# A change to a kernel

A Trainium2 kernel in Tile for eight cores. Each change is traced through the code before it is run; then its result is given, and at the end why.

## The kernel

This version passes the check below. Parts that the changes do not touch are left out, as marked.

~~~python
import math
from contextlib import ExitStack
from concourse import mybir
BF = mybir.dt.bfloat16
F32 = mybir.dt.float32
I32 = mybir.dt.int32
ALU = mybir.AluOpType
ACTF = mybir.ActivationFunctionType
AX = mybir.AxisListType
def input_shard_spec():
    return {"x": (("core_a", "core_b", "hbm"), None, None)}
def kernel(tc, ins, outs):
    nc = tc.nc
    out = outs[0]
    GROUPS = [list(range(8))]
    DT = 1.0 / 8.0
    EPS = 1e-5
    S128 = math.sqrt(128.0)
    V, A, P, TE = nc.vector, nc.scalar, nc.gpsimd, nc.tensor
    mm = nc.tensor.matmul
    GATE = [2, 0, 1, 3]
    with ExitStack() as es:
        sb = es.enter_context(tc.sbuf_pool(name="sb", bufs=1))
        wk = es.enter_context(tc.sbuf_pool(name="wk", bufs=2))
        pp = es.enter_context(tc.psum_pool(name="pp", bufs=1))
        es.enter_context(tc.manual_schedule())
        cnt = [0]
        def T(shape, dt, name):
            return sb.tile(shape, dt, name=name)
        def PS(bank, shape=(128, 512), dt=F32):
            cnt[0] += 1
            return pp.tile(list(shape), dt, name="ps%d" % cnt[0], offset=2048 * bank)
        A_sb = T([128, 4, 512], BF, "A_sb")
        xr = T([128, 2, 4, 128], BF, "xr")
        nv1 = T([128, 4, 10], BF, "nv1")
        nv2 = T([10, 512], BF, "nv2")
        W0 = T([128, 7, 128], BF, "W0")
# ... lines 38 to 41 left out
        Wihn = T([128, 4, 4, 128], BF, "Wihn")
        Whhn = T([128, 3, 4, 128], BF, "Whhn")
        w3 = T([128, 128], BF, "w3")
        fc = T([128, 128], BF, "fc")
        alp = T([128, 4], BF, "alp")
        b8 = T([128, 4, 128], BF, "b8")
# ... lines 48 to 56 left out
        idn = T([128, 128], BF, "idn")
        ones = T([128, 128], BF, "ones")
        nones = T([128, 1], BF, "nones")
        E4 = T([128, 4, 512], BF, "E4")
        V.memset(idn[:], 0.0)
        onesw = T([128, 512], BF, "onesw")
        V.memset(ones[:], 1.0)
        V.memset(onesw[:], 1.0)
        V.memset(E4[:], 0.0)
        V.memset(nones[:], -1.0)
        V.memset(b8[:], 0.0)
        P.affine_select(out=idn[:], in_=idn[:], compare_op=ALU.not_equal, fill=1.0, base=0,
                        pattern=[[-1, 128]], channel_multiplier=1)
        Cm = T([128, 128], BF, "Cm")
        P.tensor_scalar(Cm[:], idn[:], -1.0 / 128.0, None, ALU.add)
        P.affine_select(out=E4[:], in_=E4[:], compare_op=ALU.not_equal, fill=1.0, base=0,
                        pattern=[[1, 4], [-1, 512]], channel_multiplier=4)
        def col(name, j, n=1):
            nc.sync.dma_start(out=cols[:, j:j + n], in_=ins[name][:].rearrange("(c p) -> p c", p=128))
# ... lines 76 to 96 left out
        bg0c, bg1c, d3c, fcbc = cols[:, 7:8], cols[:, 8:9], cols[:, 9:10], cols[:, 10:11]
        def bc(ap, n=128):
            return ap.to_broadcast([128, n])
        def rep4(ap, k=4):
            return ap.unsqueeze(1).to_broadcast([ap.shape[0], k, 128])
        def rb(ap):
            return ap.unsqueeze(2).to_broadcast([128, ap.shape[1], 128])
        def warm(bank, n, w=512):
            p = PS(bank)
            for _ in range(n):
                mm(p[:, 0:w], lhsT=ones[:], rhs=onesw[:, 0:w], start=True, stop=True)
        warm(7, 4)
        nv1T = T([10, 4, 128], BF, "nv1T")
# ... lines 110 to 112 left out
        V.tensor_copy(out=nv1T[:], in_=p[0:10])
        mx = T([128, 4], F32, "mx")
        nmx = T([128, 4], F32, "nmx")
        ssum = T([128, 4], F32, "ssum")
        zs = []
# ... lines 118 to 124 left out
        def expo(t):
            e = wk.tile([128, 512], BF, name="e")
            A.activation(e[:], zs[t][:], ACTF.Exp, bias=nmx[:, t:t + 1], accum_out=ssum[:, t:t + 1])
        AT = T([128, 4, 512], BF, "AT")
        pA = [PS(b, (128, 4, 128), BF) for b in (5, 6, 7, 0)]
        for t in range(4):
            for u in range(4):
                TE.transpose(pA[u][:, t, :], A_sb[:, t, u::4], idn[:])
        def evA(eng, u):
            eng(out=AT[:, u, :].rearrange("q (p t) -> q t p", t=4), in_=pA[u][:])
        expo(0)
# ... lines 136 to 142 left out
        xT = T([128, 2, 512], BF, "xT")
# ... lines 144 to 147 left out
        A.copy(out=xT[:, 0, :].rearrange("q (p t) -> q t p", t=4), in_=p[:, 0])
        pxT = p
        def bcast(cl, name, bank, eng):
            p = PS(bank)
            for t in range(4):
                mm(p[:], lhsT=bc(cl[:, t:t + 1]), rhs=E4[:, t, :], start=(t == 0), stop=(t == 3))
            r = T([128, 512], BF, name)
            eng(out=r[:], in_=p[:])
            return r
        wt = T([128, 5, 128], F32, "wt")
        P.tensor_add(out=wt[:, 0, :], in0=W0[:, 0, :], in1=idn[:])
        P.tensor_add(out=wt[:, 1:3, :], in0=W0[:, 1:3, :], in1=W0[:, 3:5, :])
        P.tensor_copy(out=wt[:, 3:5, :], in_=W0[:, 5:7, :])
        dj = T([128, 4, 128], BF, "dj")
        for t in range(4):
            P.tensor_mul(out=dj[:, t, :], in0=A_sb[:, t, t::4], in1=idn[:])
        wm = T([128, 5], F32, "wm")
        V.tensor_reduce(out=wm[:], in_=wt[:], op=ALU.add, axis=AX.X)
        V.tensor_scalar(wm[:], wm[:], -1.0 / 128.0, None, ALU.mult)
        Wc = T([128, 5, 128], BF, "Wc")
        P.tensor_tensor(out=Wc[:], in0=wt[:], in1=rb(wm[:]), op=ALU.add)
        AE = T([128, 4, 512], BF, "AE")
        for u in range(4):
            P.tensor_add(out=AE[:, u, :], in0=AT[:, u, :], in1=E4[:, u, :])
        rs = T([128, 4], F32, "rs")
        V.reciprocal(rs[:], ssum[:])
        a4 = T([128, 4], BF, "a4")
        V.tensor_mul(out=a4[:], in0=ssum[:], in1=rs[:])
        V.tensor_copy(out=xT[:, 1, :].rearrange("q (p t) -> q t p", t=4), in_=pxT[:, 1])
        s_bc = T([128, 512], BF, "s_bc")
# ... lines 178 to 180 left out
        A.copy(out=s_bc[:], in_=p[:])
        pd = PS(4, (128, 4))
# ... lines 183 to 188 left out
        a_bc = bcast(a4, "a_bc", 3, A.copy)
        lnd = T([128, 4], F32, "lnd")
        dinv = T([128, 4], F32, "dinv")
        dinvb = T([128, 4], BF, "dinvb")
# ... lines 193 to 195 left out
        scl = T([128, 4, 2, 512], BF, "scl")
        for b in range(2):
            V.tensor_mul(out=scl[:, 0, b], in0=xT[:, b], in1=s_bc[:])
            V.tensor_mul(out=scl[:, 1, b], in0=scl[:, 0, b], in1=s_bc[:])
            V.tensor_mul(out=scl[:, 2, b], in0=xT[:, b], in1=a_bc[:])
            V.tensor_mul(out=scl[:, 3, b], in0=scl[:, 2, b], in1=a_bc[:])
        WihT = T([128, 4, 4, 128], BF, "WihT")
        WhhT = T([128, 3, 4, 128], BF, "WhhT")
        idf = T([128, 128], F32, "idf")
        wTf = T([128, 2, 128], F32, "wTf")
        dcl = T([128, 1], F32, "dcl")
        idc = T([128, 128], F32, "idc")
        M1 = T([128, 128], F32, "M1")
        M2 = T([128, 128], F32, "M2")
        M4 = T([128, 128], F32, "M4")
        Q = T([128, 9, 128], F32, "Q")
        fcf = T([128, 128], F32, "fcf")
        fcbf = T([128, 1], F32, "fcbf")
        ImM = T([128, 128], F32, "ImM")
        S = T([128, 8, 128], F32, "S")
        Fb = T([128, 9, 128], F32, "Fb")
        G = T([128, 9, 128], BF, "G")
        bin9 = T([128, 9], F32, "bin9")
        bef = T([128, 9, 128], F32, "bef")
        bet = T([128, 9, 128], BF, "bet")
        ind = T([128, 4, 256], BF, "ind")
        icol = T([128, 4], BF, "icol")
        Dg0 = T([128, 128], BF, "Dg0")
        ale = T([128, 4], F32, "ale")
        alcb = T([128, 4], BF, "alcb")
        PT = T([128, 4, 512], BF, "PT")
        tmpP = T([128, 4, 512], BF, "tmpP")
        CB = [float(math.comb(8, a)) for a in range(9)]
        def f_tr(W, D, q, bank, eng):
            p = PS(bank, (128, 4, 128), BF)
            for s in range(4):
                TE.transpose(p[:, s, :], W[:, q, GATE[s], :], idn[:])
            eng(out=D[:, q], in_=p[:])
        def f_c0():
            P.tensor_copy(out=idf[:], in_=idn[:])
            P.tensor_scalar(idc[:], idf[:], 1.0 - DT, None, ALU.mult)
            P.tensor_scalar(Q[:, 0, :], idf[:], -1.0 / 128.0, None, ALU.add)
            P.tensor_scalar(S[:, 7, :], Q[:, 0, :], DT, None, ALU.mult)
            P.tensor_copy(out=fcf[:], in_=fc[:])
            P.tensor_scalar(dcl[:], d3c, 0.0, 1.0, ALU.max, ALU.min)
            for a in range(9):
                P.memset(bin9[:, a:a + 1], CB[a])
        def f_m1():
            p = PS(1, (128, 128), BF)
            TE.transpose(p[:], w3[:], idn[:])
            A.copy(out=wTf[:, 0, :], in_=p[:])
            A.mul(wTf[:, 1, :], p[:], dcl[:, 0:1])
        def f_m2():
            p = PS(2, (128, 128))
            mm(p[:], lhsT=wTf[:, 1, :], rhs=wTf[:, 0, :], start=True, stop=True)
            V.scalar_tensor_tensor(out=M1[:], in0=p[:], scalar=DT, in1=idc[:], op0=ALU.mult, op1=ALU.add)
            P.tensor_sub(out=ImM[:], in0=idf[:], in1=M1[:])
            P.tensor_copy(out=fcbf[:], in_=fcbc)
        def f_a():
            p = PS(3, (128, 2, 128))
            mm(p[:, 0, :], lhsT=M1[:], rhs=Q[:, 0, :], start=True, stop=True, skip_group_check=True)
            mm(p[:, 1, :], lhsT=M1[:], rhs=M1[:], start=True, stop=True, skip_group_check=True)
            A.copy(out=Q[:, 1, :], in_=p[:, 0, :])
            A.copy(out=M2[:], in_=p[:, 1, :])
        def f_b():
            p = PS(5, (128, 3, 128))
            mm(p[:, 0:2, :], lhsT=M2[:], rhs=Q[:, 0:2, :], start=True, stop=True, skip_group_check=True)
            mm(p[:, 2, :], lhsT=M2[:], rhs=M2[:], start=True, stop=True, skip_group_check=True)
            A.copy(out=Q[:, 2:4, :], in_=p[:, 0:2, :])
            A.copy(out=M4[:], in_=p[:, 2, :])
        def f_c():
            p = PS(5, (128, 4, 128))
            mm(p[:], lhsT=M4[:], rhs=Q[:, 0:4, :], start=True, stop=True)
            A.copy(out=Q[:, 4:8, :], in_=p[:])
        def f_d():
            p = PS(6, (128, 128))
            mm(p[:], lhsT=M4[:], rhs=Q[:, 4, :], start=True, stop=True)
            V.tensor_copy(out=Q[:, 8, :], in_=p[:])
        def f_S(a, bank):
            p = PS(bank, (128, 128))
            mm(p[:], lhsT=ImM[:], rhs=S[:, a, :], start=True, stop=True)
            V.scalar_tensor_tensor(out=S[:, a - 1, :], in0=Q[:, 8 - a, :], scalar=DT * CB[a], in1=p[:],
                                   op0=ALU.mult, op1=ALU.add)
            if a == 1:
                P.tensor_add(out=S[:, 0, :], in0=S[:, 0, :], in1=Q[:, 0, :])
        def f_F(i, bank, eng):
            p = PS(bank, (128, 3, 128))
            mm(p[:], lhsT=fcf[:], rhs=Q[:, 3 * i:3 * i + 3, :], start=True, stop=True)
            eng(out=Fb[:, 3 * i:3 * i + 3, :], in_=p[:])
        def f_G(a):
            if a == 8:
                P.tensor_copy(out=G[:, 8, :], in_=Fb[:, 0, :])
            else:
                P.tensor_scalar(Fb[:, 8 - a, :], Fb[:, 8 - a, :], CB[a], None, ALU.mult)
                P.tensor_add(out=G[:, a, :], in0=Fb[:, 8 - a, :], in1=S[:, a, :])
        def f_B(i, bank, eng):
            p = PS(bank, (128, 3, 128))
            mm(p[:], lhsT=bc(fcbf[:]), rhs=Q[:, 3 * i:3 * i + 3, :], start=True, stop=True)
            eng(out=bef[:, 3 * i:3 * i + 3, :], in_=p[:])
            P.tensor_tensor(out=bet[:, 3 * i:3 * i + 3, :], in0=bef[:, 3 * i:3 * i + 3, :],
                            in1=rb(bin9[:, 3 * i:3 * i + 3]), op=ALU.mult)
        def f_al():
            A.activation(ale[:], alp[:], ACTF.Exp, scale=-1.0)
            V.tensor_scalar(ale[:], ale[:], 1.0, None, ALU.add)
            V.reciprocal(ale[:], ale[:])
            V.tensor_scalar(alcb[:], ale[:], 0.5 * DT, None, ALU.mult)
        def f_ind():
            P.tensor_add(out=icol[:], in0=idn[:, 0:4], in1=idn[:, 4:8])
            for s in range(4):
                P.tensor_copy(out=ind[:, s, :], in_=bc(icol[:, GATE[s]:GATE[s] + 1], 256))
            P.tensor_mul(out=Dg0[:], in0=idn[:], in1=bc(bg0c))
        def f_PT(u):
            P.tensor_sub(out=tmpP[:, u, :], in0=AT[:, u, :], in1=E4[:, u, :])
            P.tensor_mul(out=PT[:, u, :], in0=tmpP[:, u, :], in1=al_bc[:])
        x1 = T([128, 2, 4, 128], BF, "x1")
        x1d = T([128, 2, 4, 128], BF, "x1d")
        pl0 = [PS(5, (128, 4, 128)), PS(6, (128, 4, 128))]
        for b in range(2):
            mm(pl0[b][:], lhsT=bc(b0c), rhs=rep4(Cm[:]), start=True, stop=False, skip_group_check=True)
        def l0mm(b, ks):
            for k in ks:
                for t in range(4):
                    src = xT[:, b, t::4] if k == 0 else scl[:, k - 1, b, t::4]
                    mm(pl0[b][:, t, :], lhsT=src, rhs=Wc[:, k, :], start=False, stop=(t == 3 and k == 4),
                       skip_group_check=True)
# ... lines 321 to 323 left out
        di_bc = bcast(dinvb, "di_bc", 7, A.copy)
        AH = T([128, 4, 512], BF, "AH")
        for u in range(4):
            P.tensor_mul(out=AH[:, u, :], in0=AE[:, u, :], in1=di_bc[:])
        l0mm(0, (3, 4))
        l0mm(1, (1, 2, 3, 4))
# ... lines 330 to 334 left out
        f_c0()
        def sumsq(p, n, eng, name):
            if eng is A:
                ss = T([128, n], F32, "ss" + name)
                for t in range(n):
                    j2 = wk.tile([128, 128], BF, name="j2a")
                    A.activation(j2[:], p[:, t, :], ACTF.Square, accum_out=ss[:, t:t + 1])
                return ss[:], 1.0 / 128.0
            st = T([128, n, 6], F32, "st" + name)
            mv = T([128, n, 2], F32, "mv" + name)
            for t in range(n):
                V.bn_stats(out=st[:, t, :], in_=p[:, t, :])
            for t in range(n):
                V.bn_aggr(out=mv[:, t, :], in_=st[:, t, :])
            return mv[:, :, 1], 1.0
        def rstd_act(r, ss, scale, n, name):
            l = wk.tile([128, n], F32, name="ln" + name)
            A.activation(l[:], ss, ACTF.Ln, scale=scale, bias=EPS)
            A.activation(r, l[:], ACTF.Exp, scale=-0.5)
        r0 = [T([128, 4], F32, "rl0_%d" % b) for b in range(2)]
# ... lines 355 to 360 left out
        A.copy(out=W12T[:], in_=pW12[:])
        f_m1()
        f_m2()
        f_a()
        warm(1, 3)
# ... lines 366 to 369 left out
        agT = T([128, 2, 512], BF, "agT")
        pag = [PS(7), PS(0)]
        for b in range(2):
            for u in range(4):
                mm(pag[b][:], lhsT=x1d[:, b, u, :], rhs=AH[:, u, :], start=(u == 0), stop=(u == 3))
            A.copy(out=agT[:, b, :], in_=pag[b][:])
        h1p = {}
        st1 = T([128, 2, 2, 6], F32, "st1")
        for b in range(2):
            for c in range(2):
                p = PS(1 + 2 * b + c)
# ... lines 381 to 383 left out
        for c in range(2):
            V.bn_aggr(out=snd1[:, c, 1:3], in_=st1[:, c, :, :])
        for b in range(2):
            for t in range(4):
                A.mul(x1[:, b, t, :], pl0[b][:, t, :], r0[b][:, t:t + 1])
        def send(snd, n, name):
            rcv = T([128, 8, n, 3], F32, name)
            with tc.collective(replica_groups=GROUPS, shared_outs=[rcv[:]], sems=1) as cc:
                inc = cc.remote_dma_broadcast_einops(rcv[:].rearrange("p r c k -> p r (c k)"),
                                                     snd[:].rearrange("p c k -> p (c k)"),
                                                     remote_sem=cc.sems[0], repeat="R p f -> S p R f")
                cc.wait_inc(cc.sems[0], inc, acquire=[rcv[:]])
            return rcv
        def bn_scale(rcv, n, gam, bet, name):
            mv = T([128, n, 2], F32, name + "mv")
            for c in range(n):
                V.bn_aggr(out=mv[:, c, :], in_=rcv[:, :, c, :])
            rstd = T([128, n], F32, name + "r")
            l = T([128, n], F32, name + "l")
            A.activation(l[:], mv[:, :, 1], ACTF.Ln, bias=EPS)
            A.activation(rstd[:], l[:], ACTF.Exp, scale=-0.5)
            sc = T([128, n], F32, name + "sc")
            nsc = T([128, n], F32, name + "nsc")
            sh = T([128, n], F32, name + "sh")
            V.scalar_tensor_tensor(out=nsc[:], in0=rstd[:], scalar=-1.0, in1=gam, op0=ALU.mult, op1=ALU.mult)
            V.tensor_mul(out=sc[:], in0=rstd[:], in1=gam)
            for c in range(n):
                V.scalar_tensor_tensor(out=sh[:, c:c + 1], in0=mv[:, c, 0:1], scalar=nsc[:, c:c + 1],
                                       in1=bet[:, c:c + 1], op0=ALU.mult, op1=ALU.add)
            return sc, sh
        rcv1 = send(snd1, 2, "rcv1")
        f_S(7, 0)
        f_b()
        f_tr(Wihn, WihT, 0, 6, A.copy)
        f_tr(Wihn, WihT, 1, 7, A.copy)
        f_c()
        warm(0, 2)
# ... lines 421 to 435 left out
        V.bn_aggr(out=snd2[:, 0, 1:3], in_=st2[:])
        rcv2 = send(snd2, 1, "rcv2")
        px2 = [PS(1, (128, 4, 128)), PS(2, (128, 4, 128))]
        for b in range(2):
            mm(px2[b][:], lhsT=idn[:], rhs=x1[:, b], start=True, stop=False, skip_group_check=True)
        f_ind()
        f_d()
        f_F(0, 3, V.tensor_copy)
        f_F(1, 4, V.tensor_copy)
        f_F(2, 5, V.tensor_copy)
        sc2, sh2 = bn_scale(rcv2, 1, g2c, be2c, "e2")
        SC = T([128, 128], BF, "SC")
        DC = T([128, 128], BF, "DC")
        V.tensor_scalar(SC[:], Cm[:], sc2[:, 0:1], None, ALU.mult)
        V.tensor_scalar(DC[:], Cm[:], sh2[:, 0:1], None, ALU.mult)
        f_al()
        for b in range(2):
            f_tr(Wihn, WihT, 2 + b, 6 + b, V.tensor_copy)
        warm(0, 2)
# ... lines 455 to 460 left out
        ssx = [sumsq(px2[0], 4, A, "x2"), sumsq(px2[1], 4, V, "x2")]
# ... lines 462 to 464 left out
        hT = T([128, 2, 512], BF, "hT")
# ... lines 466 to 468 left out
        pa = [PS(0), PS(3)]
# ... lines 470 to 473 left out
        f_S(6, 5)
        f_S(5, 6)
        pb = [PS(4), PS(7)]
# ... lines 477 to 480 left out
        al_bc = bcast(alcb, "al_bc", 5, V.tensor_copy)
        f_S(4, 6)
        pc = [PS(1, (128, 4, 128)), PS(2, (128, 4, 128))]
# ... lines 484 to 488 left out
        f_S(3, 5)
        for q in range(3):
            f_tr(Whhn, WhhT, q, 6, V.tensor_copy)
        A.preload_act_table_set("sigmoid_and_others")
        pe = [PS(0), PS(3)]
# ... lines 494 to 500 left out
        f_S(2, 5)
        f_S(1, 6)
        for u in range(4):
            f_PT(u)
        for a in range(8, -1, -1):
            f_G(a)
        HB = T([128, 2, 512], BF, "HB")
# ... lines 508 to 517 left out
        NU = len(units[0])
        def pre(b, i):
            if i >= NU:
                return
            u = units[b][i]
            n, q, k = u["n"], u["q"], u["k"]
            if n == 128:
                g = PS(2 * b + i % 2, (128, 4, 128))
            else:
                g = PS(2 * (2 * b + i % 2), (128, 4, 256))
            u["g"] = g
            if n == 128:
                mm(g[:], lhsT=b8[:, q, :], rhs=ind[:, :, 0:n], start=True, stop=False, skip_group_check=True)
            else:
                mm(g[:, 0:2, 0:n], lhsT=b8[:, q, :], rhs=ind[:, 0:2, 0:n], start=True, stop=False,
                   skip_group_check=True)
                s = 3 if k == 0 else 2
                mm(g[:, s:4, 0:n], lhsT=b8[:, q, :], rhs=ind[:, s:4, 0:n], start=True, stop=False,
                   skip_group_check=True)
            if k > 0:
                for j in range(4):
                    mm(g[:, j, 0:n], lhsT=WihT[:, q, j, :], rhs=u["x"], start=False, stop=False, skip_group_check=True)
        def rec(b, i):
            u = units[b][i]
            g, n, q, k = u["g"], u["n"], u["q"], u["k"]
            for j in ((0, 1, 2, 3) if k else (0, 1, 3)):
                if k:
                    mm(g[:, j, 0:n], lhsT=WhhT[:, q - 1, j, :], rhs=units[b][i - 1]["h"], start=False,
                       stop=True, skip_group_check=True)
                else:
                    mm(g[:, j, 0:n], lhsT=WihT[:, q, j, :], rhs=u["x"], start=False, stop=True, skip_group_check=True)
        def gates(b, i):
            u = units[b][i]
            g, n, k = u["g"], u["n"], u["k"]
            gt = wk.tile([128, 256], BF, name="gt%d" % b)
            sg = wk.tile([128, 3, 256], BF, name="sg%d" % b)
            u["sg"] = sg
            A.activation(gt[:, 0:n], g[:, 0, 0:n], ACTF.Tanh)
            e = 3 if k else 2
            A.activation(sg[:, 0:e - 1, 0:n], g[:, 1:e, 0:n], ACTF.Sigmoid)
            c = wk.tile([128, 256], BF, name="c%d" % b)
            u["c"] = c
            if k:
                fcv = wk.tile([128, 256], BF, name="fc%d" % b)
                V.tensor_mul(out=c[:, 0:n], in0=sg[:, 0, 0:n], in1=gt[:, 0:n])
                V.tensor_mul(out=fcv[:, 0:n], in0=sg[:, 1, 0:n], in1=units[b][i - 1]["c"][:, 0:n])
                V.tensor_add(out=c[:, 0:n], in0=c[:, 0:n], in1=fcv[:, 0:n])
            else:
                V.tensor_mul(out=c[:, 0:n], in0=sg[:, 0, 0:n], in1=gt[:, 0:n])
        def outp(b, i):
            u = units[b][i]
            g, n = u["g"], u["n"]
            sg = u["sg"]
            A.activation(sg[:, 2, 0:n], g[:, 3, 0:n], ACTF.Sigmoid)
            tcn = wk.tile([128, 256], BF, name="tc%d" % b)
            A.activation(tcn[:, 0:n], u["c"][:, 0:n], ACTF.Tanh)
            if u["last"]:
                V.tensor_mul(out=u["dst"], in0=sg[:, 2, 0:n], in1=tcn[:, 0:n])
            else:
                h = wk.tile([128, 256], BF, name="h%d" % b)
                V.tensor_mul(out=h[:, 0:n], in0=sg[:, 2, 0:n], in1=tcn[:, 0:n])
                u["h"] = h[:, 0:n]
        x3 = T([128, 2, 4, 128], BF, "x3")
        x3T = T([128, 2, 4, 128], BF, "x3T")
        mh = T([128, 8], F32, "mh")
        P.memset(mh[:], -0.5)
        st3 = T([128, 2, 4, 6], F32, "st3")
        mv3 = T([128, 2, 4, 2], F32, "mv3")
        ve3 = T([128, 2, 4], F32, "ve3")
        r3 = T([128, 2, 4], F32, "r3")
        p3 = {}
        def l_mm(b, ts, bank):
            p3[b, ts] = PS(bank, (128, len(ts), 128))
            for i, t in enumerate(ts):
                p = p3[b, ts][:, i, :]
                mm(p, lhsT=idn[:], rhs=x2[:, b, t, :], start=(i == 0), stop=False, skip_group_check=True)
                mm(p, lhsT=HB[:, b, t::4], rhs=Cm[:], start=False, stop=(i == len(ts) - 1), skip_group_check=True)
        def l_st(b, ts, t):
            V.bn_stats(out=st3[:, b, t, :], in_=p3[b, ts][:, t - ts[0], :])
        def l_ag(b, t):
            V.bn_aggr(out=mv3[:, b, t, :], in_=st3[:, b, t, :])
        def l_no(b, ts, t):
            V.tensor_scalar(x3[:, b, t, :], p3[b, ts][:, t - ts[0], :], r3[:, b, t:t + 1], None, ALU.mult)
        def l_tr(b, ts, bank, eng):
            p = PS(bank, (128, len(ts), 128), BF)
            for i, t in enumerate(ts):
                TE.transpose(p[:, i, :], x3[:, b, t, :], idn[:])
            eng(out=x3T[:, b, ts[0]:ts[-1] + 1, :], in_=p[:])
        T012, T3 = (0, 1, 2), (3,)
        pre(0, 0)
        pre(1, 0)
        for i in range(NU):
# ... lines 610 to 615 left out
            if i == 7:
                l_mm(0, T012, 4)
                l_mm(1, T012, 5)
            if i == 8:
                l_st(1, T012, 0)
                l_st(1, T012, 1)
            if i == 10:
                l_no(0, T012, 2)
                l_no(1, T012, 0)
                l_no(1, T012, 1)
            outp(0, i)
            outp(1, i)
            if i == 7:
                for t in T012:
                    l_st(0, T012, t)
                f_B(0, 6, V.tensor_copy)
            if i == 8:
                l_st(1, T012, 2)
                for b in range(2):
                    for t in T012:
                        l_ag(b, t)
                P.tensor_scalar(ve3[:, :, 0:3], mv3[:, :, 0:3, 1], EPS, None, ALU.add)
                P.tensor_tensor(out=r3[:, :, 0:3], in0=ve3[:, :, 0:3], in1=mh[:, 0:6].rearrange("p (b t) -> p b t", b=2),
                                op=ALU.pow)
                f_B(1, 7, V.tensor_copy)
            if i == 9:
                f_B(2, 6, V.tensor_copy)
                l_no(0, T012, 0)
                l_no(0, T012, 1)
        A.preload_act_table_set("natural_log_exp_and_others")
        l_mm(0, T3, 0)
        l_mm(1, T3, 1)
# ... lines 648 to 651 left out
        l_no(1, T012, 2)
        l_tr(0, T012, 6, V.tensor_copy)
# ... lines 654 to 657 left out
        l_tr(0, T3, 7, A.copy)
        l_tr(1, T012, 6, A.copy)
# ... lines 660 to 663 left out
        for b in range(2):
            Zp = None
            for a in range(8, -1, -1):
                base = 4 * b + 2 * (a % 2)
                ps = [PS(base + h, (128, 2, 128)) for h in range(2)]
                def tl(t):
                    return ps[t // 2][:, t % 2, :]
# ... lines 671 to 680 left out
                Z = wk.tile([128, 4, 128], BF if a > 0 else F32, name="Z%d" % (a > 0))
# ... lines 682 to 686 left out
            for t in range(4):
                j2 = wk.tile([128, 128], BF, name="j3%d" % (t % 2))
# ... lines 689 to 708 left out
~~~

## The check

Each version is built for the chip and then run in the instruction-level simulator with its race detector on. The run must end, and the outputs must be finite and agree with the reference within bounds. A version can fail by a data race, a semaphore race, a deadlock, NaN or inf, wrong values, a read of memory that it has not written, or a refusal by the build. The simulator fills memory that was never written with NaN and refuses most reads of bytes that still belong to an earlier tile. Tile gives a tile its slot at its first write; tiles of one tag take their slots in the order in which the code first writes them, while other ready work may be reordered; a deadlock over slots is found when the kernel is built.

## Change 1, to the kernel above

~~~diff
--- before.py
+++ after.py
@@ -58,10 +58,10 @@
         ones = T([128, 128], BF, "ones")
         nones = T([128, 1], BF, "nones")
         E4 = T([128, 4, 512], BF, "E4")
+        onesw = T([128, 512], BF, "onesw")
         V.memset(idn[:], 0.0)
-        onesw = T([128, 512], BF, "onesw")
+        V.memset(onesw[:], 1.0)
         V.memset(ones[:], 1.0)
-        V.memset(onesw[:], 1.0)
         V.memset(E4[:], 0.0)
         V.memset(nones[:], -1.0)
         V.memset(b8[:], 0.0)
@@ -101,104 +101,6 @@
             return ap.unsqueeze(1).to_broadcast([ap.shape[0], k, 128])
         def rb(ap):
             return ap.unsqueeze(2).to_broadcast([128, ap.shape[1], 128])
-        def warm(bank, n, w=512):
-            p = PS(bank)
-            for _ in range(n):
-                mm(p[:, 0:w], lhsT=ones[:], rhs=onesw[:, 0:w], start=True, stop=True)
-        warm(7, 4)
-        nv1T = T([10, 4, 128], BF, "nv1T")
-        p = PS(0, (128, 4, 128), BF)
-        for t in range(4):
-            TE.transpose(p[0:10, t, :], nv1[:, t, :], idn[:])
-        V.tensor_copy(out=nv1T[:], in_=p[0:10])
-        mx = T([128, 4], F32, "mx")
-        nmx = T([128, 4], F32, "nmx")
-        ssum = T([128, 4], F32, "ssum")
-        zs = []
-        for t in range(4):
-            p = PS(1 + t)
-            mm(p[:], lhsT=nv1T[:, t, :], rhs=nv2[:], start=True, stop=True)
-            z = T([128, 512], F32, "z%d" % t)
-            V.tensor_scalar(z[:], p[:], 0.0, 0.0, ALU.max, ALU.max, accum_out=mx[:, t:t + 1])
-            V.tensor_scalar(nmx[:, t:t + 1], mx[:, t:t + 1], -1.0, None, ALU.mult)
-            zs.append(z)
-        def expo(t):
-            e = wk.tile([128, 512], BF, name="e")
-            A.activation(e[:], zs[t][:], ACTF.Exp, bias=nmx[:, t:t + 1], accum_out=ssum[:, t:t + 1])
-        AT = T([128, 4, 512], BF, "AT")
-        pA = [PS(b, (128, 4, 128), BF) for b in (5, 6, 7, 0)]
-        for t in range(4):
-            for u in range(4):
-                TE.transpose(pA[u][:, t, :], A_sb[:, t, u::4], idn[:])
-        def evA(eng, u):
-            eng(out=AT[:, u, :].rearrange("q (p t) -> q t p", t=4), in_=pA[u][:])
-        expo(0)
-        expo(1)
-        evA(A.copy, 0)
-        expo(2)
-        evA(A.copy, 1)
-        expo(3)
-        evA(V.tensor_copy, 2)
-        evA(V.tensor_copy, 3)
-        xT = T([128, 2, 512], BF, "xT")
-        p = PS(1, (128, 2, 4, 128), BF)
-        for b in range(2):
-            for t in range(4):
-                TE.transpose(p[:, b, t, :], xr[:, b, t, :], idn[:])
-        A.copy(out=xT[:, 0, :].rearrange("q (p t) -> q t p", t=4), in_=p[:, 0])
-        pxT = p
-        def bcast(cl, name, bank, eng):
-            p = PS(bank)
-            for t in range(4):
-                mm(p[:], lhsT=bc(cl[:, t:t + 1]), rhs=E4[:, t, :], start=(t == 0), stop=(t == 3))
-            r = T([128, 512], BF, name)
-            eng(out=r[:], in_=p[:])
-            return r
-        wt = T([128, 5, 128], F32, "wt")
-        P.tensor_add(out=wt[:, 0, :], in0=W0[:, 0, :], in1=idn[:])
-        P.tensor_add(out=wt[:, 1:3, :], in0=W0[:, 1:3, :], in1=W0[:, 3:5, :])
-        P.tensor_copy(out=wt[:, 3:5, :], in_=W0[:, 5:7, :])
-        dj = T([128, 4, 128], BF, "dj")
-        for t in range(4):
-            P.tensor_mul(out=dj[:, t, :], in0=A_sb[:, t, t::4], in1=idn[:])
-        wm = T([128, 5], F32, "wm")
-        V.tensor_reduce(out=wm[:], in_=wt[:], op=ALU.add, axis=AX.X)
-        V.tensor_scalar(wm[:], wm[:], -1.0 / 128.0, None, ALU.mult)
-        Wc = T([128, 5, 128], BF, "Wc")
-        P.tensor_tensor(out=Wc[:], in0=wt[:], in1=rb(wm[:]), op=ALU.add)
-        AE = T([128, 4, 512], BF, "AE")
-        for u in range(4):
-            P.tensor_add(out=AE[:, u, :], in0=AT[:, u, :], in1=E4[:, u, :])
-        rs = T([128, 4], F32, "rs")
-        V.reciprocal(rs[:], ssum[:])
-        a4 = T([128, 4], BF, "a4")
-        V.tensor_mul(out=a4[:], in0=ssum[:], in1=rs[:])
-        V.tensor_copy(out=xT[:, 1, :].rearrange("q (p t) -> q t p", t=4), in_=pxT[:, 1])
-        s_bc = T([128, 512], BF, "s_bc")
-        p = PS(2)
-        for u in range(4):
-            mm(p[:], lhsT=ones[:], rhs=AT[:, u, :], start=(u == 0), stop=(u == 3))
-        A.copy(out=s_bc[:], in_=p[:])
-        pd = PS(4, (128, 4))
-        for t in range(4):
-            for u in range(4):
-                mm(pd[:, t:t + 1], lhsT=AT[:, u, t::4], rhs=ones[:, 0:1], start=(u == 0), stop=False)
-            for u in range(4):
-                mm(pd[:, t:t + 1], lhsT=A_sb[:, u, t::4], rhs=ones[:, 0:1], start=False, stop=False)
-            mm(pd[:, t:t + 1], lhsT=dj[:, t, :], rhs=nones[:], start=False, stop=True)
-        a_bc = bcast(a4, "a_bc", 3, A.copy)
-        lnd = T([128, 4], F32, "lnd")
-        dinv = T([128, 4], F32, "dinv")
-        dinvb = T([128, 4], BF, "dinvb")
-        A.activation(lnd[:], pd[:], ACTF.Ln, bias=1.0)
-        A.activation(dinvb[:], lnd[:], ACTF.Exp, scale=-0.5)
-        A.activation(dinv[:], lnd[:], ACTF.Exp, scale=-0.5)
-        scl = T([128, 4, 2, 512], BF, "scl")
-        for b in range(2):
-            V.tensor_mul(out=scl[:, 0, b], in0=xT[:, b], in1=s_bc[:])
-            V.tensor_mul(out=scl[:, 1, b], in0=scl[:, 0, b], in1=s_bc[:])
-            V.tensor_mul(out=scl[:, 2, b], in0=xT[:, b], in1=a_bc[:])
-            V.tensor_mul(out=scl[:, 3, b], in0=scl[:, 2, b], in1=a_bc[:])
         WihT = T([128, 4, 4, 128], BF, "WihT")
         WhhT = T([128, 3, 4, 128], BF, "WhhT")
         idf = T([128, 128], F32, "idf")
@@ -236,21 +138,12 @@
             P.tensor_scalar(idc[:], idf[:], 1.0 - DT, None, ALU.mult)
             P.tensor_scalar(Q[:, 0, :], idf[:], -1.0 / 128.0, None, ALU.add)
             P.tensor_scalar(S[:, 7, :], Q[:, 0, :], DT, None, ALU.mult)
-            P.tensor_copy(out=fcf[:], in_=fc[:])
-            P.tensor_scalar(dcl[:], d3c, 0.0, 1.0, ALU.max, ALU.min)
             for a in range(9):
                 P.memset(bin9[:, a:a + 1], CB[a])
-        def f_m1():
-            p = PS(1, (128, 128), BF)
-            TE.transpose(p[:], w3[:], idn[:])
-            A.copy(out=wTf[:, 0, :], in_=p[:])
-            A.mul(wTf[:, 1, :], p[:], dcl[:, 0:1])
         def f_m2():
             p = PS(2, (128, 128))
             mm(p[:], lhsT=wTf[:, 1, :], rhs=wTf[:, 0, :], start=True, stop=True)
             V.scalar_tensor_tensor(out=M1[:], in0=p[:], scalar=DT, in1=idc[:], op0=ALU.mult, op1=ALU.add)
-            P.tensor_sub(out=ImM[:], in0=idf[:], in1=M1[:])
-            P.tensor_copy(out=fcbf[:], in_=fcbc)
         def f_a():
             p = PS(3, (128, 2, 128))
             mm(p[:, 0, :], lhsT=M1[:], rhs=Q[:, 0, :], start=True, stop=True, skip_group_check=True)
@@ -258,17 +151,17 @@
             A.copy(out=Q[:, 1, :], in_=p[:, 0, :])
             A.copy(out=M2[:], in_=p[:, 1, :])
         def f_b():
-            p = PS(5, (128, 3, 128))
+            p = PS(0, (128, 3, 128))
             mm(p[:, 0:2, :], lhsT=M2[:], rhs=Q[:, 0:2, :], start=True, stop=True, skip_group_check=True)
             mm(p[:, 2, :], lhsT=M2[:], rhs=M2[:], start=True, stop=True, skip_group_check=True)
             A.copy(out=Q[:, 2:4, :], in_=p[:, 0:2, :])
             A.copy(out=M4[:], in_=p[:, 2, :])
         def f_c():
-            p = PS(5, (128, 4, 128))
+            p = PS(1, (128, 4, 128))
             mm(p[:], lhsT=M4[:], rhs=Q[:, 0:4, :], start=True, stop=True)
             A.copy(out=Q[:, 4:8, :], in_=p[:])
         def f_d():
-            p = PS(6, (128, 128))
+            p = PS(2, (128, 128))
             mm(p[:], lhsT=M4[:], rhs=Q[:, 4, :], start=True, stop=True)
             V.tensor_copy(out=Q[:, 8, :], in_=p[:])
         def f_S(a, bank):
@@ -307,6 +200,113 @@
         def f_PT(u):
             P.tensor_sub(out=tmpP[:, u, :], in0=AT[:, u, :], in1=E4[:, u, :])
             P.tensor_mul(out=PT[:, u, :], in0=tmpP[:, u, :], in1=al_bc[:])
+        def warm(bank, n, w=512):
+            p = PS(bank)
+            for _ in range(n):
+                mm(p[:, 0:w], lhsT=onesw[:, 0:128], rhs=onesw[:, 0:w], start=True, stop=True)
+        f_c0()
+        warm(7, 5, 384)
+        nv1T = T([10, 4, 128], BF, "nv1T")
+        p = PS(0, (128, 4, 128), BF)
+        for t in range(4):
+            TE.transpose(p[0:10, t, :], nv1[:, t, :], idn[:])
+        V.tensor_copy(out=nv1T[:], in_=p[0:10])
+        warm(7, 3, 256)
+        mx = T([128, 4], F32, "mx")
+        nmx = T([128, 4], F32, "nmx")
+        ssum = T([128, 4], F32, "ssum")
+        zs = []
+        for t in range(4):
+            p = PS(1 + t)
+            mm(p[:], lhsT=nv1T[:, t, :], rhs=nv2[:], start=True, stop=True)
+            z = T([128, 512], F32, "z%d" % t)
+            V.tensor_scalar(z[:], p[:], 0.0, 0.0, ALU.max, ALU.max, accum_out=mx[:, t:t + 1])
+            V.tensor_scalar(nmx[:, t:t + 1], mx[:, t:t + 1], -1.0, None, ALU.mult)
+            zs.append(z)
+        def expo(t):
+            e = wk.tile([128, 512], BF, name="e")
+            A.activation(e[:], zs[t][:], ACTF.Exp, bias=nmx[:, t:t + 1], accum_out=ssum[:, t:t + 1])
+        AT = T([128, 4, 512], BF, "AT")
+        pA = [PS(b, (128, 4, 128), BF) for b in (5, 6, 7, 0)]
+        for t in range(4):
+            for u in range(4):
+                TE.transpose(pA[u][:, t, :], A_sb[:, t, u::4], idn[:])
+        def evA(eng, u):
+            eng(out=AT[:, u, :].rearrange("q (p t) -> q t p", t=4), in_=pA[u][:])
+        expo(0)
+        expo(1)
+        evA(A.copy, 0)
+        expo(2)
+        evA(A.copy, 1)
+        expo(3)
+        evA(V.tensor_copy, 2)
+        evA(V.tensor_copy, 3)
+        xT = T([128, 2, 512], BF, "xT")
+        p = PS(1, (128, 2, 4, 128), BF)
+        for b in range(2):
+            for t in range(4):
+                TE.transpose(p[:, b, t, :], xr[:, b, t, :], idn[:])
+        A.copy(out=xT[:, 0, :].rearrange("q (p t) -> q t p", t=4), in_=p[:, 0])
+        pxT = p
+        def bcast(cl, name, bank, eng):
+            p = PS(bank)
+            for t in range(4):
+                mm(p[:], lhsT=bc(cl[:, t:t + 1]), rhs=E4[:, t, :], start=(t == 0), stop=(t == 3))
+            r = T([128, 512], BF, name)
+            eng(out=r[:], in_=p[:])
+            return r
+        wt = T([128, 5, 128], F32, "wt")
+        P.tensor_add(out=wt[:, 0, :], in0=W0[:, 0, :], in1=idn[:])
+        P.tensor_add(out=wt[:, 1:3, :], in0=W0[:, 1:3, :], in1=W0[:, 3:5, :])
+        P.tensor_copy(out=wt[:, 3:5, :], in_=W0[:, 5:7, :])
+        dj = T([128, 4, 128], BF, "dj")
+        for t in range(4):
+            P.tensor_mul(out=dj[:, t, :], in0=A_sb[:, t, t::4], in1=idn[:])
+        P.tensor_scalar(dcl[:], d3c, 0.0, 1.0, ALU.max, ALU.min)
+        wm = T([128, 5], F32, "wm")
+        V.tensor_reduce(out=wm[:], in_=wt[:], op=ALU.add, axis=AX.X)
+        V.tensor_scalar(wm[:], wm[:], -1.0 / 128.0, None, ALU.mult)
+        Wc = T([128, 5, 128], BF, "Wc")
+        P.tensor_tensor(out=Wc[:], in0=wt[:], in1=rb(wm[:]), op=ALU.add)
+        AE = T([128, 4, 512], BF, "AE")
+        for u in range(2):
+            P.tensor_add(out=AE[:, u, :], in0=AT[:, u, :], in1=E4[:, u, :])
+        rs = T([128, 4], F32, "rs")
+        V.reciprocal(rs[:], ssum[:])
+        a4 = T([128, 4], BF, "a4")
+        V.tensor_mul(out=a4[:], in0=ssum[:], in1=rs[:])
+        V.tensor_copy(out=xT[:, 1, :].rearrange("q (p t) -> q t p", t=4), in_=pxT[:, 1])
+        s_bc = T([128, 512], BF, "s_bc")
+        p = PS(2)
+        for u in range(4):
+            mm(p[:], lhsT=ones[:], rhs=AT[:, u, :], start=(u == 0), stop=(u == 3))
+        A.copy(out=s_bc[:], in_=p[:])
+        a_bc = bcast(a4, "a_bc", 3, A.copy)
+        pd = PS(4, (128, 4))
+        for t in range(4):
+            for u in range(4):
+                mm(pd[:, t:t + 1], lhsT=AT[:, u, t::4], rhs=ones[:, 0:1], start=(u == 0), stop=False)
+            for u in range(4):
+                mm(pd[:, t:t + 1], lhsT=A_sb[:, u, t::4], rhs=ones[:, 0:1], start=False, stop=False)
+            mm(pd[:, t:t + 1], lhsT=dj[:, t, :], rhs=nones[:], start=False, stop=True)
+        p_m1 = PS(1, (128, 128), BF)
+        TE.transpose(p_m1[:], w3[:], idn[:])
+        lnd = T([128, 4], F32, "lnd")
+        dinv = T([128, 4], F32, "dinv")
+        dinvb = T([128, 4], BF, "dinvb")
+        A.activation(lnd[:], pd[:], ACTF.Ln, bias=1.0)
+        A.activation(dinvb[:], lnd[:], ACTF.Exp, scale=-0.5)
+        A.activation(dinv[:], lnd[:], ACTF.Exp, scale=-0.5)
+        A.copy(out=wTf[:, 0, :], in_=p_m1[:])
+        A.mul(wTf[:, 1, :], p_m1[:], dcl[:, 0:1])
+        scl = T([128, 4, 2, 512], BF, "scl")
+        for b in range(2):
+            V.tensor_mul(out=scl[:, 0, b], in0=xT[:, b], in1=s_bc[:])
+            V.tensor_mul(out=scl[:, 1, b], in0=scl[:, 0, b], in1=s_bc[:])
+            if b == 0:
+                V.tensor_add(out=AE[:, 2:4, :], in0=AT[:, 2:4, :], in1=E4[:, 2:4, :])
+            V.tensor_mul(out=scl[:, 2, b], in0=xT[:, b], in1=a_bc[:])
+            V.tensor_mul(out=scl[:, 3, b], in0=scl[:, 2, b], in1=a_bc[:])
         x1 = T([128, 2, 4, 128], BF, "x1")
         x1d = T([128, 2, 4, 128], BF, "x1d")
         pl0 = [PS(5, (128, 4, 128)), PS(6, (128, 4, 128))]
@@ -323,16 +323,21 @@
         l0mm(0, (1, 2))
         di_bc = bcast(dinvb, "di_bc", 7, A.copy)
         AH = T([128, 4, 512], BF, "AH")
-        for u in range(4):
+        for u in range(2):
             P.tensor_mul(out=AH[:, u, :], in0=AE[:, u, :], in1=di_bc[:])
+        V.tensor_mul(out=AH[:, 2:4, :], in0=AE[:, 2:4, :], in1=di_bc[:].unsqueeze(1).to_broadcast([128, 2, 512]))
         l0mm(0, (3, 4))
+        f_m2()
+        P.tensor_sub(out=ImM[:], in0=idf[:], in1=M1[:])
+        P.tensor_copy(out=fcf[:], in_=fc[:])
+        P.tensor_copy(out=fcbf[:], in_=fcbc)
+        f_ind()
         l0mm(1, (1, 2, 3, 4))
         W12T = T([128, 4, 128], BF, "W12T")
         p = PS(0, (128, 4, 128), BF)
         for j, s in enumerate([W1n[:, 0, :], W1n[:, 1, :], W2n[:, 0:128], W2n[:, 128:256]]):
             TE.transpose(p[:, j, :], s, idn[:])
         pW12 = p
-        f_c0()
         def sumsq(p, n, eng, name):
             if eng is A:
                 ss = T([128, n], F32, "ss" + name)
@@ -359,33 +364,36 @@
             V.tensor_mul(out=rd0[b][:], in0=r0[b][:], in1=dinv[:])
             V.tensor_tensor(out=x1d[:, b], in0=pl0[b][:], in1=rb(rd0[b][:]), op=ALU.mult)
         A.copy(out=W12T[:], in_=pW12[:])
-        f_m1()
-        f_m2()
         f_a()
-        warm(1, 3)
+        warm(1, 5)
         snd1 = T([128, 2, 3], F32, "snd1")
         snd2 = T([128, 1, 3], F32, "snd2")
         P.memset(snd1[:], 1.0)
         P.memset(snd2[:], 1.0)
         agT = T([128, 2, 512], BF, "agT")
         pag = [PS(7), PS(0)]
-        for b in range(2):
-            for u in range(4):
-                mm(pag[b][:], lhsT=x1d[:, b, u, :], rhs=AH[:, u, :], start=(u == 0), stop=(u == 3))
-            A.copy(out=agT[:, b, :], in_=pag[b][:])
         h1p = {}
         st1 = T([128, 2, 2, 6], F32, "st1")
-        for b in range(2):
+        def agg1(b, us):
+            for u in us:
+                mm(pag[b][:], lhsT=x1d[:, b, u, :], rhs=AH[:, u, :], start=(u == 0), stop=(u == 3))
+        def w1mm(b):
             for c in range(2):
-                p = PS(1 + 2 * b + c)
+                p = PS(3 + 2 * b + c)
                 mm(p[:], lhsT=W12T[:, c, :], rhs=agT[:, b, :], start=True, stop=True)
                 V.bn_stats(out=st1[:, c, b, :], in_=p[:])
                 h1p[b, c] = p
+        for b in range(2):
+            V.tensor_tensor(out=x1[:, b], in0=pl0[b][:], in1=rb(r0[b][:]), op=ALU.mult)
+        agg1(0, range(4))
+        A.copy(out=agT[:, 0, :], in_=pag[0][:])
+        agg1(1, range(3))
+        w1mm(0)
+        agg1(1, (3,))
+        A.copy(out=agT[:, 1, :], in_=pag[1][:])
+        w1mm(1)
         for c in range(2):
             V.bn_aggr(out=snd1[:, c, 1:3], in_=st1[:, c, :, :])
-        for b in range(2):
-            for t in range(4):
-                A.mul(x1[:, b, t, :], pl0[b][:, t, :], r0[b][:, t:t + 1])
         def send(snd, n, name):
             rcv = T([128, 8, n, 3], F32, name)
             with tc.collective(replica_groups=GROUPS, shared_outs=[rcv[:]], sems=1) as cc:
@@ -412,12 +420,10 @@
                                        in1=bet[:, c:c + 1], op0=ALU.mult, op1=ALU.add)
             return sc, sh
         rcv1 = send(snd1, 2, "rcv1")
-        f_S(7, 0)
+        f_tr(Wihn, WihT, 0, 1, A.copy)
+        f_tr(Wihn, WihT, 1, 2, A.copy)
         f_b()
-        f_tr(Wihn, WihT, 0, 6, A.copy)
-        f_tr(Wihn, WihT, 1, 7, A.copy)
-        f_c()
-        warm(0, 2)
+        warm(1, 4)
         sc1, sh1 = bn_scale(rcv1, 2, g1c, be1c, "e1")
         oT = T([128, 2, 512], BF, "oT")
         st2 = T([128, 2, 6], F32, "st2")
@@ -435,62 +441,51 @@
             A.copy(out=oT[:, b, :], in_=po[b][:])
         V.bn_aggr(out=snd2[:, 0, 1:3], in_=st2[:])
         rcv2 = send(snd2, 1, "rcv2")
-        px2 = [PS(1, (128, 4, 128)), PS(2, (128, 4, 128))]
+        f_c()
+        px2 = [PS(3, (128, 4, 128)), PS(4, (128, 4, 128))]
         for b in range(2):
             mm(px2[b][:], lhsT=idn[:], rhs=x1[:, b], start=True, stop=False, skip_group_check=True)
-        f_ind()
-        f_d()
-        f_F(0, 3, V.tensor_copy)
-        f_F(1, 4, V.tensor_copy)
-        f_F(2, 5, V.tensor_copy)
+        f_tr(Whhn, WhhT, 0, 5, A.copy)
+        warm(6, 4)
         sc2, sh2 = bn_scale(rcv2, 1, g2c, be2c, "e2")
         SC = T([128, 128], BF, "SC")
         DC = T([128, 128], BF, "DC")
         V.tensor_scalar(SC[:], Cm[:], sc2[:, 0:1], None, ALU.mult)
         V.tensor_scalar(DC[:], Cm[:], sh2[:, 0:1], None, ALU.mult)
-        f_al()
-        for b in range(2):
-            f_tr(Wihn, WihT, 2 + b, 6 + b, V.tensor_copy)
-        warm(0, 2)
         x2 = T([128, 2, 4, 128], BF, "x2")
         for b in range(2):
             for t in range(4):
                 mm(px2[b][:, t, :], lhsT=oT[:, b, t::4], rhs=SC[:], start=False, stop=False, skip_group_check=True)
             mm(px2[b][:], lhsT=ones[:], rhs=rep4(DC[:]), start=False, stop=True, skip_group_check=True)
         rx = [T([128, 4], F32, "rx2_%d" % b) for b in range(2)]
+        warm(6, 4)
         ssx = [sumsq(px2[0], 4, A, "x2"), sumsq(px2[1], 4, V, "x2")]
         for b in range(2):
             rstd_act(rx[b][:], *ssx[b], 4, "x2%d" % b)
             V.tensor_tensor(out=x2[:, b], in0=px2[b][:], in1=rb(rx[b][:]), op=ALU.mult)
+        f_al()
         hT = T([128, 2, 512], BF, "hT")
         ag = T([128, 2, 512], BF, "ag")
         h1 = T([128, 2, 512], BF, "h1")
         gr = T([128, 2, 4, 128], BF, "gr")
-        pa = [PS(0), PS(3)]
+        pa = [PS(0), PS(1)]
         for b in range(2):
             for u in range(4):
                 mm(pa[b][:], lhsT=x2[:, b, u, :], rhs=AT[:, u, :], start=(u == 0), stop=(u == 3))
             (A.copy if b == 0 else V.tensor_copy)(out=ag[:, b, :], in_=pa[b][:])
-        f_S(6, 5)
-        f_S(5, 6)
-        pb = [PS(4), PS(7)]
+        pb = [PS(2), PS(5)]
         for b in range(2):
             mm(pb[b][:], lhsT=Dg0[:], rhs=s_bc[:], start=True, stop=False)
             mm(pb[b][:], lhsT=Wg0[:], rhs=ag[:, b, :], start=False, stop=True)
             A.activation(h1[:, b, :], pb[b][:], ACTF.Relu)
-        al_bc = bcast(alcb, "al_bc", 5, V.tensor_copy)
-        f_S(4, 6)
-        pc = [PS(1, (128, 4, 128)), PS(2, (128, 4, 128))]
+        pc = [PS(3, (128, 4, 128)), PS(4, (128, 4, 128))]
         for b in range(2):
             mm(pc[b][:], lhsT=bc(bg1c), rhs=rep4(idn[:]), start=True, stop=False, skip_group_check=True)
             for t in range(4):
                 mm(pc[b][:, t, :], lhsT=h1[:, b, t::4], rhs=Wg1[:], start=False, stop=(t == 3), skip_group_check=True)
             (A.copy if b == 0 else V.tensor_copy)(out=gr[:, b], in_=pc[b][:])
-        f_S(3, 5)
-        for q in range(3):
-            f_tr(Whhn, WhhT, q, 6, V.tensor_copy)
         A.preload_act_table_set("sigmoid_and_others")
-        pe = [PS(0), PS(3)]
+        pe = [PS(0), PS(1)]
         for b in range(2):
             for u in range(4):
                 mm(pe[b][:], lhsT=gr[:, b, u, :], rhs=AT[:, u, :], start=(u == 0), stop=(u == 3))
@@ -498,12 +493,6 @@
                 A.activation(hT[:, b, :], pe[b][:], ACTF.Relu)
             else:
                 V.tensor_scalar(hT[:, b, :], pe[b][:], 0.0, None, ALU.max)
-        f_S(2, 5)
-        f_S(1, 6)
-        for u in range(4):
-            f_PT(u)
-        for a in range(8, -1, -1):
-            f_G(a)
         HB = T([128, 2, 512], BF, "HB")
         units = []
         for b in range(2):
@@ -521,19 +510,11 @@
                 return
             u = units[b][i]
             n, q, k = u["n"], u["q"], u["k"]
-            if n == 128:
-                g = PS(2 * b + i % 2, (128, 4, 128))
-            else:
-                g = PS(2 * (2 * b + i % 2), (128, 4, 256))
+            g = PS(2 * ((2 * i + b) % 3), (128, 4, 256))
             u["g"] = g
-            if n == 128:
-                mm(g[:], lhsT=b8[:, q, :], rhs=ind[:, :, 0:n], start=True, stop=False, skip_group_check=True)
-            else:
-                mm(g[:, 0:2, 0:n], lhsT=b8[:, q, :], rhs=ind[:, 0:2, 0:n], start=True, stop=False,
-                   skip_group_check=True)
-                s = 3 if k == 0 else 2
-                mm(g[:, s:4, 0:n], lhsT=b8[:, q, :], rhs=ind[:, s:4, 0:n], start=True, stop=False,
-                   skip_group_check=True)
+            mm(g[:, 0:2, 0:n], lhsT=b8[:, q, :], rhs=ind[:, 0:2, 0:n], start=True, stop=False, skip_group_check=True)
+            s = 3 if k == 0 else 2
+            mm(g[:, s:4, 0:n], lhsT=b8[:, q, :], rhs=ind[:, s:4, 0:n], start=True, stop=False, skip_group_check=True)
             if k > 0:
                 for j in range(4):
                     mm(g[:, j, 0:n], lhsT=WihT[:, q, j, :], rhs=u["x"], start=False, stop=False, skip_group_check=True)
@@ -604,8 +585,73 @@
                 TE.transpose(p[:, i, :], x3[:, b, t, :], idn[:])
             eng(out=x3T[:, b, ts[0]:ts[-1] + 1, :], in_=p[:])
         T012, T3 = (0, 1, 2), (3,)
+        VC = V.tensor_copy
+        def fl(i, pos):
+            if pos == 0:
+                if i == 0:
+                    f_tr(Wihn, WihT, 2, 6, VC)
+                elif i == 1:
+                    f_tr(Whhn, WhhT, 1, 6, VC)
+                elif i == 2:
+                    f_d()
+                    f_F(0, 6, VC)
+                elif i == 3:
+                    f_S(5, 7)
+                elif i == 4:
+                    f_S(3, 7)
+                elif i == 5:
+                    f_S(1, 7)
+                elif i == 6:
+                    f_B(1, 6, VC)
+                elif i == 7:
+                    l_mm(0, T012, 6)
+                    l_mm(1, T012, 7)
+                elif i == 8:
+                    l_st(1, T012, 0)
+                    l_st(1, T012, 1)
+                elif i == 10:
+                    l_no(0, T012, 2)
+                    l_no(1, T012, 0)
+            else:
+                if i == 0:
+                    f_tr(Wihn, WihT, 3, 7, VC)
+                    f_S(7, 6)
+                elif i == 1:
+                    f_tr(Whhn, WhhT, 2, 7, VC)
+                    f_S(6, 6)
+                elif i == 2:
+                    f_F(1, 7, VC)
+                elif i == 3:
+                    f_S(4, 6)
+                    f_F(2, 7, VC)
+                elif i == 4:
+                    f_S(2, 6)
+                    f_B(0, 7, VC)
+                    for a in range(8, 0, -1):
+                        f_G(a)
+                elif i == 5:
+                    f_G(0)
+                elif i == 6:
+                    f_B(2, 7, VC)
+                elif i == 7:
+                    for t in T012:
+                        l_st(0, T012, t)
+                elif i == 8:
+                    l_st(1, T012, 2)
+                    for b in range(2):
+                        for t in T012:
+                            l_ag(b, t)
+                    P.tensor_scalar(ve3[:, :, 0:3], mv3[:, :, 0:3, 1], EPS, None, ALU.add)
+                    P.tensor_tensor(out=r3[:, :, 0:3], in0=ve3[:, :, 0:3],
+                                    in1=mh[:, 0:6].rearrange("p (b t) -> p b t", b=2), op=ALU.pow)
+                elif i == 9:
+                    l_no(0, T012, 0)
+                    l_no(0, T012, 1)
         pre(0, 0)
         pre(1, 0)
+        al_bc = bcast(alcb, "al_bc", 6, VC)
+        for u in range(4):
+            f_PT(u)
         for i in range(NU):
             rec(0, i)
             gates(0, i)
@@ -613,50 +659,27 @@
             gates(1, i)
             pre(0, i + 1)
             pre(1, i + 1)
-            if i == 7:
-                l_mm(0, T012, 4)
-                l_mm(1, T012, 5)
-            if i == 8:
-                l_st(1, T012, 0)
-                l_st(1, T012, 1)
-            if i == 10:
-                l_no(0, T012, 2)
-                l_no(1, T012, 0)
-                l_no(1, T012, 1)
+            fl(i, 0)
             outp(0, i)
             outp(1, i)
-            if i == 7:
-                for t in T012:
-                    l_st(0, T012, t)
-                f_B(0, 6, V.tensor_copy)
-            if i == 8:
-                l_st(1, T012, 2)
-                for b in range(2):
-                    for t in T012:
-                        l_ag(b, t)
-                P.tensor_scalar(ve3[:, :, 0:3], mv3[:, :, 0:3, 1], EPS, None, ALU.add)
-                P.tensor_tensor(out=r3[:, :, 0:3], in0=ve3[:, :, 0:3], in1=mh[:, 0:6].rearrange("p (b t) -> p b t", b=2),
-                                op=ALU.pow)
-                f_B(1, 7, V.tensor_copy)
-            if i == 9:
-                f_B(2, 6, V.tensor_copy)
-                l_no(0, T012, 0)
-                l_no(0, T012, 1)
+            fl(i, 1)
         A.preload_act_table_set("natural_log_exp_and_others")
-        l_mm(0, T3, 0)
-        l_mm(1, T3, 1)
+        l_tr(0, T012, 6, VC)
+        l_mm(0, T3, 2)
+        l_mm(1, T3, 3)
+        warm(5, 2)
         l_st(0, T3, 3)
         l_st(1, T3, 3)
         l_ag(0, 3)
         l_ag(1, 3)
+        l_no(1, T012, 1)
         l_no(1, T012, 2)
-        l_tr(0, T012, 6, V.tensor_copy)
         A.activation(ve3[:, :, 3], mv3[:, :, 3, 1], ACTF.Ln, bias=EPS)
         A.activation(r3[:, :, 3], ve3[:, :, 3], ACTF.Exp, scale=-0.5)
         l_no(0, T3, 3)
         l_no(1, T3, 3)
-        l_tr(0, T3, 7, A.copy)
-        l_tr(1, T012, 6, A.copy)
+        l_tr(1, T012, 7, A.copy)
+        l_tr(0, T3, 6, A.copy)
         l_tr(1, T3, 7, A.copy)
         fin = T([128, 2, 4, 128], BF, "fin")
         every = T([128, 8, 2, 4, 128], BF, "every")
~~~

### Trace

1. The hunks, in order.
- Memsets: `onesw` moved before `ones`.
- The prologue from `warm` to `scl` moves below the `f_*` definitions. `warm` takes `onesw[:, 0:128]` as lhsT, and `f_c0()` runs first.
- `fcf`, `dcl`, `ImM` and `fcbf` writes leave their helpers; `f_m1` becomes inline `p_m1` in bank 1; `f_b`, `f_c`, `f_d` go to banks 0, 1, 2.
- `AE` and `AH` are split between P and V. `pd` comes after `a_bc`. `f_m2` and `f_ind` come earlier.
- First aggregation: `agg1`/`w1mm`, `h1p` in banks 3 to 6, `x1` by V.
- Wait windows: `f_tr` banks 1, 2, 5; `px2` 3, 4; `pa` 0, 1; `pb` 2, 5; `pc` 3, 4; `pe` 0, 1.
- `pre`: `g = PS(2 * ((2 * i + b) % 3), (128, 4, 256))`, two banks for every n.
- `fl(i, pos)` distributes `f_S`, `f_F`, `f_G`, `f_B`, `f_tr` and the `l_*` calls in banks 6 and 7; the tail uses banks 2, 3, 5, 6, 7.

2. Prologue writers. `idn` is filled before `f_c0`, which needs only `idn`. It writes `idf`, `idc`, `Q[:, 0]`, `S[:, 7]` and `bin9`. Is `dcl` written before `A.mul(wTf[:, 1, :], p_m1[:], dcl[:, 0:1])`? Yes, on P after the `dj` loop. `fcf`, `fcbf` and `ImM` are written after `f_m2`, before any `f_F`, `f_B` or `f_S`. `onesw` is memset whole before `warm`, whose lhsT is 128 by 128 bf16.

3. Prologue banks. Bank 7 has two warms and then `pA[2]`. Bank 1 has z0, then `pxT`, then `p_m1`. Does `p_m1` overwrite `pxT[:, 1]`? The V copy of `pxT[:, 1]` into `xT` precedes the `p_m1` transpose in code, so the tile's release covers it. Bank 2 goes from `s_bc` to `f_m2`, bank 3 from `a_bc` to `f_a`; each earlier tile has its evacuation in code first. No collision follows.

4. `AE`/`AH`. P writes u 0 and 1 and V writes `[:, 2:4]`; all four are covered, and `AH` is split likewise. The operands lie in SBUF. `di_bc` broadcast to [128, 2, 512] fits. `x1` on V has `pl0` as its only PSUM input and `rb(r0)` in SBUF, so the Trainium skill's limit of one PSUM tensor input per VectorE instruction holds. Both `x1` writes precede `w1mm(1)`, which puts 5 and 6 over `pl0`.

5. `agg1(1, range(3))`, then `w1mm(0)`, then u = 3. Does an interleaved group spoil `pag[1]`? It is in bank 0, `w1mm(0)` in banks 3 and 4. By the Trainium skill's PSUM page a first matmul clears only its own bank, so bank 0 keeps its written-bits. `f_b` in bank 0 comes after the copy of `pag[1]`. Closed.

6. Lines 421 to 435, which name the banks of `po`, are left out. With `h1p` in 3 to 6, `f_tr` in 1 and 2 and `f_b` in 0, nothing printed decides a clash. `px2` in 3 and 4 follows in code.

7. Middle banks. `f_c` in bank 1 is copied by ACT before `pa[1]`. `pb[0]` in 2 follows `f_tr` of q = 1, `pb[1]` in 5 follows `f_tr(Whhn, 0)`. `pc` in 3 and 4 follows `x2`, the last read of `px2`. `pe` follows the `ag` copies. `f_al` still precedes `al_bc`, and its Exp comes before the sigmoid preload.

8. The new `g` slots. i = 0: b0 in 0-1, b1 in 2-3. i = 1: b0 in 4-5, b1 has 3 % 3 = 0, so 0-1 again. `pre(1, 1)` stands before `outp(0, 0)`, which still reads `g[:, 3]` of the tile in 0-1. Do these wait on each other for ever? PE stops at `pre(1, 1)` until ACT has done the Sigmoid of `outp(0, 0)`. ACT has before it only `gates(0, 0)` and `gates(1, 0)`, fed by `rec` matmuls already ahead on PE. `fl(0, 0)` evacuates with `VC`, so no ACT work there needs a later PE instruction. The Sigmoid needs neither V nor the blocked matmul; it runs, the tile is released and PE goes on.

9. The same at a middle trip, i = 5: g(0,5) has 10 % 3 = 1, g(1,5) 11 % 3 = 2, g(0,6) 12 % 3 = 0, g(1,6) 13 % 3 = 1. Again only b0's own tile is waited for, and every `fl(i, 0)` branch uses V, P and PE only. `pre(0, i + 1)` lands on g(1, i-1), whose reads lie in the trip before.

10. Does the builder accept a first write that stands before the old tile's last read? The old branches did this already: a 256-wide `g(0, i)` over two banks followed by 128-wide units in `2 * b + i % 2` lands on it, bank 1 for even i and bank 2 for odd i. `l_mm` in 4 and 5 at i = 7 rules out 256-wide b1 units there, so that change of width happens if 256-wide units exist, as the code suggests. Engine-by-engine progress resolves it.

11. n = 128 in the 256-stride tile. Gates 0 and 1 share one bank, 2 and 3 the next; each bank gets its own `start=True` bias matmul. For k = 0, gate 2 is neither written nor read. Closed.

12. Weights. Before the loop `WihT` 0, 1 and `WhhT` 0 exist. `fl(0, ·)` adds `WihT` 2 and 3, `fl(1, ·)` adds `WhhT` 1 and 2. With q rising by one per unit, `pre(b, 1)` needs 1, `pre(b, 2)` needs 2, issued after `fl(0, ·)`, and `rec(b, 2)` needs `WhhT` 1, written in `fl(1, 0)`. The units' q values are left out.

13. The chain in `fl`. `f_d` precedes `f_F(2)`. `f_S` runs 7, 6, 5, 4, 3, 2, 1 at trips 0, 1, 3, 3, 4, 4, 5. `f_G` 8 to 1 follows `f_S(2)` and all `f_F`; `f_G(0)` follows `f_S(1)`. `f_B` 0, 1, 2 end at trip 6, before `l_mm` takes banks 6 and 7. All producers precede.

14. Tail. Bank 6 holds p3[0] until `l_no(0, T012, 2)` at i = 10, then `l_tr(0, T012, 6)`. Bank 7 holds p3[1] until `l_no(1, T012, 2)`, then `l_tr(1, T012, 7)`. All eight `x3` parts are written before their transposes. T3 in 2 and 3 and the warm in 5 meet finished `g` tiles.

15. Weighing: no certain fault is found. The riskiest access is `pre(1, i + 1)` over g(0, i), closed by the ACT Sigmoid in `outp(0, i)` depending on nothing behind the blocked matmul. Residual doubt lies in the unseen `po` banks and q order. The forecast is that the version passes.

Verdict before the run: it passes the check (chance of passing: 77 in 100).

### Result

The version deadlocked.

~~~text
concourse.bass_interp.DeadlockException: Deadlock detected!
Tile ps65_896 (needed by I-897, InstMatmult from kernel.py::165) is waiting for a slot of tag 'offset=4096 bytes=2048 bufs=1 align_bytes=32' of pool 'pp' (bufs=1); live tiles on the bytes of that tag's free slots: ps64_889.
If tiles on the same bytes must be live at the same time, give one of them other bytes, for example with offset= or a larger ring window.
Core 0, ins I-898, InstTensorCopy from kernel.py::166 deadlocked waiting for instruction I-897, InstMatmult from kernel.py::165 to complete in instruction I-898
Core 0, ins I-900, InstMatmult from kernel.py::176 deadlocked waiting for instruction I-897, InstMatmult from kernel.py::165 to start in instruction I-900
Core 0, ins I-901, InstTensorCopy from kernel.py::177 deadlocked waiting for instruction I-900, InstMatmult from kernel.py::176 to complete in instruction I-901
Core 0, ins I-901, InstTensorCopy from kernel.py::177 deadlocked waiting for instruction I-898, InstTensorCopy from kernel.py::166 to start in instruction I-901
Core 0, ins I-906, InstTensorTensor from kernel.py::559 deadlocked waiting for instruction I-901, InstTensorCopy from kernel.py::177 to start in instruction I-906
Core 0, ins I-911, InstTensorTensor from kernel.py::559 deadlocked waiting for instruction I-906, InstTensorTensor from kernel.py::559 to start in instruction I-911
Core 0, ins I-913, InstMatmult from kernel.py::176 deadlocked waiting for instruction I-900, InstMatmult from kernel.py::176 to start in instruction I-913
Core 0, ins I-914, InstTensorCopy from kernel.py::177 deadlocked waiting for instruction I-913, InstMatmult from kernel.py::176 to complete in instruction I-914
Core 0, ins I-914, InstTensorCopy from kernel.py::177 deadlocked waiting for instruction I-911, InstTensorTensor from kernel.py::559 to start in instruction I-914
Core 0, ins I-915, InstMatmult from kernel.py::526 deadlocked waiting for instruction I-906, InstTensorTe
~~~

## Trying a fix

The message says that ps65_896, needed by matmult I-897, waits for the slot at offset 4096, which is bank 2, while ps64_889 is live on it. The copy I-898 waits for I-897, which fits `f_d` with its `p = PS(2, (128, 128))`. `fl(2, 0)` calls `f_d` just after `pre(1, 3)`. There (2 * 3 + 1) % 3 = 1, so g(1, 3) has taken banks 2 and 3. Its last read is in `outp(1, 3)`, fed by `rec(1, 3)`, which stands behind I-897 on PE. Neither can move; the printed message is cut at I-915. The change set this off by moving `f_d` into the loop while giving it bank 2. A repair must supply a bank outside 0 to 5. Bank 7 was evacuated in `fl(1, 1)`, and bank 6 serves `f_F(0, 6, VC)` next. The other `fl` calls already use 6 or 7.

~~~diff
--- before.py
+++ after.py
@@ -162,5 +162,5 @@
             A.copy(out=Q[:, 4:8, :], in_=p[:])
         def f_d():
-            p = PS(2, (128, 128))
+            p = PS(7, (128, 128))
             mm(p[:], lhsT=M4[:], rhs=Q[:, 4, :], start=True, stop=True)
             V.tensor_copy(out=Q[:, 8, :], in_=p[:])
~~~

Bank 7 is free once V has copied the transposes of `f_tr(Whhn, WhhT, 2, 7, VC)`, and its next tile, `f_F(1, 7, VC)`, follows the copy of `f_d` in code, so PE waits only for V work already fed. No `g` tile reaches banks 6 and 7. The doubt left is a fault that the deadlock hid in later trips or the tail, or a race around the left-out `po` lines. The printed banks show none, so passing is likely. Chance of passing: 86 in 100.

The patched version passed the check.

The run confirms that moving `f_d` to bank 7 cures the deadlock, and no second fault showed; the patched version was not run on a chip. Only that bank changed, so the change stays whole. "A repair must supply a bank outside 0 to 5" is too strong: at trip 2, banks 4 and 5 hold g(1, 2), whose last read is fed by `rec(1, 2)`, already ahead on PE. `f_F(1, 7, VC)` now waits for the copy of `f_d`.

## Why change 1 failed

By the stated check a tile takes its slot at its first write. Where tiles placed by offset overlap, Tile makes that write wait for the last use of the tiles written earlier on its bytes. That last use must therefore not depend on work queued behind the write. In the starting kernel `f_d` wrote bank 6 before the loop, with no g tile live, so no such circle could form.

On a chip. The build stops while the instructions are being ordered, so no program exists and nothing reaches a chip.

The trace in hindsight. Step 9 went wrong, with step 1 behind it. Step 1 noted `f_d` in bank 2, yet described the work in `fl` as "in banks 6 and 7" and left `f_d` out. Step 9 then ran trip 5 and dismissed the rest with "every `fl(i, 0)` branch uses V, P and PE only". That looked for later PE work that ACT might need, and never set the banks of the filler's own tiles against live g tiles.

Step 13 visited `f_d` but checked only that its data came before `f_F(2)`. Trip 2, taken by hand with a bank beside each tile, would have shown the clash.

Step 8's arithmetic and its argument about the Sigmoid of `outp(0, 0)` hold, and the patched version keeps that `pre`. Step 15 repeated the error: it took `pre(1, i + 1)` as the riskiest access, closed it on ACT alone, and put the remaining doubt in the `po` banks and the q order.

To carry over. When a helper with a fixed PSUM bank is moved into a loop whose tiles rotate over banks, list at each call the banks live at that point, and check that the last read of any overlapped tile does not need an instruction queued behind the helper's first write.
